# A change to a kernel

A Trainium2 kernel in raw Bass. Each change is traced through the code before it is run; then its result is given, and at the end why.

## The inputs

From the reference program:

~~~python
kernel_name = 'mk_flamingo_gated_d2_seqx_r8_be4e16'
~~~

The reference program's inputs, by name, type and shape:

~~~text
x: float32 [4, 512, 128]
ctx_1024: float32 [4, 77, 128]
mask_SxS2_ik0: int32 [512, 77]
g_xattn: float32 [2]
g_ffn: float32 [2]
L0_xattn_Wq: float32 [128, 128]
L0_xattn_Wkv: float32 [128, 256]
L0_xattn_Wo: float32 [128, 128]
L0_xattn_bo: float32 [128]
L0_ffn_Wr: float32 [128, 8]
L0_ffn_br: float32 [8]
L0_ffn_W1: float32 [8, 128, 256]
L0_ffn_b1: float32 [8, 256]
L0_ffn_W2: float32 [8, 256, 128]
L0_ffn_b2: float32 [8, 128]
L1_xattn_Wq: float32 [128, 128]
L1_xattn_bq: float32 [128]
L1_xattn_Wk: float32 [128, 128]
L1_xattn_bk: float32 [128]
L1_xattn_Wv: float32 [128, 128]
L1_xattn_bv: float32 [128]
L1_xattn_Wo: float32 [128, 128]
L1_xattn_bo: float32 [128]
L1_ffn_w_gate: float32 [8, 128]
L1_ffn_w_gate_proj: float32 [8, 256, 128]
L1_ffn_w_up_proj: float32 [8, 256, 128]
L1_ffn_w_down_proj: float32 [8, 128, 256]
~~~

## The kernel

This version passes the check below. Parts that the changes do not touch are left out, as marked.

~~~python
from contextlib import ExitStack
import concourse.bass as bass
from concourse import mybir
F32 = mybir.dt.float32
F32R = mybir.dt.float32r
BF16 = mybir.dt.bfloat16
I32 = mybir.dt.int32
ALU = mybir.AluOpType
ACT = mybir.ActivationFunctionType
AX = mybir.AxisListType
P = 128
D = 128
LAYERS = 2
NB, SEQ, KEYS = 4, 512, 77
TPB = SEQ // P
# ... lines 16 to 18 left out
GROUPS, HPG = 4, 4
GK = HPG * KEYS
KT = 3
KROWS = 103
KSIZE = [min(KROWS, GK - KROWS * j) for j in range(KT)]
NS = KT * GROUPS
SCALE = float(HD) ** -0.5
EPS = 1e-5
E, HID = 8, 256
HC = HID // P
# ... lines 29 to 31 left out
SHORT = 4
# ... lines 33 to 36 left out
BLOCKS = REGION // P
DUMMY = E * BLOCKS
PAY = D + 2
FW = [2 * HID + D + HC, 3 * HID]
NOROW = 1 << 20
C_ID, C_COS, C_SIN = 0, P, P + SEQ
C_HM = C_SIN + SEQ
C_HMV = C_HM + HPG
C_U = C_HMV + KT * 32
C_DESC = C_U + P
C_EB = C_DESC + E
C_K128 = C_EB + E
# ... lines 49 to 54 stand in the diff
W_BQ = W_BR + E
W_BK = W_BQ + 1
W_END = W_BK + 1
SCORE_BANKS, RING = 2, 3
# ... lines 59 to 67 left out
FRONT = {"results", "stats", "normalise", "turn", "project", "high", "low"}
SECOND_FRONT = 6
LAST = NS * (NB - 1)
# ... lines 71 to 78 stand in the diff
    return [b for b in range(NB) if (SECOND_FRONT if b == 1 and stage in FRONT else NS * b) + AT[stage] == k]
def max_units(k):
    found = []
    for b in range(NB):
        i = k - NS * b - MAX_FIRST
        if 0 <= i < len(MAX_UNITS):
            found += [(b, sum(MAX_UNITS[:i]) + u) for u in range(MAX_UNITS[i])]
    return found
def bcast(ap, axis, n):
    ap = ap.unsqueeze(axis)
# ... lines 89 to 95 stand in the diff
            return ctx.enter_context(nc.sbuf_tensor(name, shape, dt))
        def pb(name):
            return ctx.enter_context(nc.psum_tensor(name, [P, 512], F32))
# ... lines 99 to 106 stand in the diff
        ident = cst[:, C_ID:C_ID + P]
        cos, sin = cst[:, C_COS:C_COS + SEQ], cst[:, C_SIN:C_SIN + SEQ]
        hm = cst[:, C_HM:C_HM + HPG]
        hmv = cst[:, C_HMV:C_HMV + KT * 32].rearrange("p (j c) -> p j c", j=KT)
        desc, ebase = cst[:, C_DESC:C_DESC + E], cst[:, C_EB:C_EB + E]
        probs = [sb(f"probs{i}", [P, NS, SEQ]) for i in range(2)]
        spare = [probs[i][:, :, :].rearrange("p s c -> p (s c)") for i in range(2)]
        augf = spare[1][:, 0:GROUPS * GK]
        aug = sb("aug", [P, GROUPS, GK], F32R)
# ... lines 116 to 121 stand in the diff
        w = [sb(f"w{l}", [P, W_END]) for l in range(LAYERS)]
        prefix16 = sb("prefix16", [P, P], BF16)
# ... lines 124 to 130 stand in the diff
        ks_by_head = ks[:, :, :, :].rearrange("p g b c -> p (g b) c")
        vb = sb("vb", [P, KT, NB, D])
        tgbo = [sb(f"tgbo{l}", [P, D]) for l in range(LAYERS)]
# ... lines 134 to 137 left out
        nrm = sb("nrm", [P, TPB, D])
        nT = sb("nT", [P, SEQ])
        qr1 = sb("qr1", [P, SEQ])
        qr2 = sb("qr2", [P, SEQ])
        qhl = [sb(f"qhl{i}", [P, SEQ], F32R) for i in range(2)]
        qs = [sb(f"qs{i}", [P, GROUPS, SEQ], F32R) for i in range(3)]
        negm = sb("negm", [P, TPB, HEADS])
        negmh = sb("negmh", [P, TPB, HEADS], F32R)
        augt = [sb(f"augt{l}", [P, TPB, P]) for l in range(LAYERS)]
        augT = [sb(f"augT{i}", [P, SEQ], F32R) for i in range(2)]
        maskT = sb("maskT", [P, SEQ], F32R)
# ... lines 149 to 185 left out
        meta = [sb(f"meta{l}", [1, 2, FT[l]], I32) for l in range(LAYERS)]
        pad_row = sb("pad_row", [1, E])
        pad_at = [sb(f"pad_at{l}", [1, E], I32) for l in range(LAYERS)]
        xt = [sb(f"xt{i}", [P, PAY])[:, :] for i in range(SHORT)] + [spare[1][:, (8 + i) * SEQ:(8 + i) * SEQ + PAY] for i in range(SLOTS - SHORT)]
# ... lines 190 to 195 left out
        yb = [qr1[:, i * D:(i + 1) * D] for i in range(SHORT)]
        yo = [sb(f"yo{i}", [P, D]) for i in range(SHORT)]
        yin = [[sb(f"yin{b}", [P, SEQ])[:, :] for b in range(NB)], [probs[1][:, b, :] for b in range(NB)]]
        ps_s = [pb(f"ps_s{i}") for i in range(SCORE_BANKS)]
        ps_a = [pb(f"ps_a{i}") for i in range(RING)]
        ps_t = pb("ps_t")
        ps_n = pb("ps_n")
        ps_d = pb("ps_d")
# ... lines 204 to 224 stand in the diff
        rdx_ok = sem("rdx_ok")
        den_tr, rd_ok, rd_tr, att_ok = sem("den_tr"), sem("rd_ok"), sem("rd_tr"), sem("att_ok")
        xb_ok = sem("xb_ok")
        var2, rstd2_ok, nrm2_ok, pay_tr, nT2_ok = sem("var2"), sem("rstd2_ok"), sem("nrm2_ok"), sem("pay_tr"), sem("nT2_ok")
        pay2_ok = sem("pay2_ok")
        sh_ok, ex_ok, ohs_ok, slot_ok, scattered = sem("sh_ok"), sem("ex_ok"), sem("ohs_ok"), sem("slot_ok"), sem("scattered")
        meta_ok = sem("meta_ok")
        s_dve, s_act, s_pool = sem("s_dve"), sem("s_act"), sem("s_pool")
        def per_layer(name):
            return [sem(f"{name}{l}") for l in range(LAYERS)]
        f_ld = [[sem(f"f_ld{l}_{i}") for i in range(SLOTS)] for l in range(LAYERS)]
        f_xtr, f_xT, f_up, f_hid, f_dn = map(per_layer, ("f_xtr", "f_xT", "f_up", "f_hid", "f_dn"))
        f_th, f_y, f_silu, f_turn = map(per_layer, ("f_th", "f_y", "f_silu", "f_turn"))
        f_put = [[sem(f"f_put{l}_{i}") for i in range(SHORT)] for l in range(LAYERS)]
        y_ld = [[[sem(f"y_ld{l}_{b}_{c}") for c in range(CHOICES[l])] for b in range(NB)] for l in range(LAYERS)]
        x_ok, o_put = sem("x_ok"), sem("o_put")
        block = ctx.enter_context(nc.Block())
        def score_tile(s):
            return s // GROUPS, s % GROUPS
# ... lines 244 to 250 left out
            body(0, True)
            with eng.Fori(1, FT[l] // SLOTS) as r:
                body(r, False)
# ... lines 254 to 287 stand in the diff
                    def offsets(row, last):
                        _, values = nc.values_load_multi_w_load_instructions(
                            meta[l][0:1, row, bass.ds(r * SLOTS, SLOTS)], engines=(mybir.EngineType.SP,), min_val=0, max_val=last,
                            skip_runtime_bounds_check_because="plan clamps it")
                        return values
                    weights_at, rows_from = offsets(0, (E - 1) * P * FW[l]), offsets(1, DUMMY * P * PAY)
                    def load_weights(i):
                        sp.dma_start(fw[i][:, 0:FW[l]], f_in[l].rearrange("e p f -> (e p f)")[bass.ds(weights_at[i], P * FW[l])].rearrange("(p f) -> p f", p=P)).then_inc(f_ld[l][i], 16)
                    def load_rows(i):
                        sp.dma_start(xt[i], routed[l].rearrange("k c -> (k c)")[bass.ds(rows_from[i], P * PAY)].rearrange("(p c) -> p c", p=P)).then_inc(f_ld[l][i], 16)
# ... lines 298 to 300 left out
                    if first:
                        sp.wait_ge(scattered, 16 * sum(CHOICES[:l + 1]) * NT)
                        sp.wait_ge(padded[l], 16 * (E + 1))
                    for i in range(SLOTS):
                        if not first:
                            sp.wait_ge(f_y[l], (r - 1) * SLOTS + i + 1)
                            sp.sem_inc(f_turn[l], 1)
# ... lines 308 to 310 left out
                rounds(sp, l, body)
            def load_results(l):
                for i in range(SHORT):
                    sp.wait_ge(f_put[l][i], 16 * (FT[l] // SHORT))
                for b in range(NB):
                    for c in range(CHOICES[l]):
                        src = expert_out[l][c * TOKENS + b * SEQ:c * TOKENS + (b + 1) * SEQ, :].rearrange("(t p) d -> p t d", p=P)
                        if l and not c:
                            sp.wait_ge(x_ok, b + 1)
# ... lines 320 to 335 stand in the diff
                sp.wait_ge(x_ok, NB + b + 1)
                sp.dma_start(out[:, b * TPB:(b + 1) * TPB, :], x[:, b * TPB:(b + 1) * TPB, :]).then_inc(o_put, 16)
            sp.wait_ge(o_put, 16 * NB)
        @block.gpsimd
        def _(pool):
            chain = Count()
# ... lines 342 to 347 stand in the diff
                nc.gpsimd.memset(augt[l][:, :, :], 0.0)
                nc.gpsimd.memset(run[l][:, 0, :], 0.0)
            nc.gpsimd.memset(rows_at[0][:, :], 0).then_inc(s_const, 1)
            def power(var, ve_, rstd_, done, n):
                pool.wait_ge(var, n + 1)
                link(nc.gpsimd.tensor_scalar(ve_[:, :], (mv if var is var1 else mv2)[:, :, 1], EPS, None, ALU.add))
                nc.gpsimd.tensor_tensor(rstd_[:, :], ve_[:, :], half[:, :], ALU.pow).then_inc(done, 1)
            def add_q(n):
                pool.wait_ge(rot_ok, n + 1)
                if n:
                    pool.wait_ge(ql_ok, n)
                nc.gpsimd.tensor_tensor(qr1[:, :], qr1[:, :], qr2[:, :], ALU.add).then_inc(q_ok, 1)
            def add_bias(n):
                l, b = divmod(n, NB)
                pool.wait_ge(s_tgbo, l + 1)
                pool.wait_ge(nrm_ok, n + 1)
                xb = x[:, b * TPB:(b + 1) * TPB, :]
                nc.gpsimd.tensor_tensor(xb, xb, bcast(tgbo[l][:, :], 1, TPB), ALU.add).then_inc(xb_ok, 1)
# ... lines 366 to 376 left out
            def second_copy(n):
                b = n % NB
                pool.wait_ge(nrm2_ok, n + 1)
                nc.gpsimd.tensor_copy(pay[1][:, b * TPB:(b + 1) * TPB, 0:D], pay[0][:, b * TPB:(b + 1) * TPB, 0:D]).then_inc(pay2_ok, 1)
# ... lines 381 to 409 left out
                put_tiles(l)
        @block.scalar
        def _(act):
# ... lines 413 to 430 stand in the diff
                if n >= 2:
                    act.wait_ge(sc_full, NS * (n - 1))
                nc.scalar.activation(augT[n % 2][:, :], ps_t[:, :], ACT.Copy).then_inc(augT_ok, 1)
            def exps(n, s):
                j, g = score_tile(s)
                act.wait_ge(sc_full, NS * n + s + 1)
                if n >= 2 and s == 0:
                    act.wait_ge(pv_ok, KT * (n - 1))
                nc.scalar.activation(probs[n % 2][0:KSIZE[j], s, :], ps_s[(NS * n + s) % SCORE_BANKS][0:KSIZE[j], :], ACT.Exp, scale=SCALE).then_inc(exp_ok, 1)
            def copy_nd(n):
                act.wait_ge(pv_ok, KT * (n + 1))
                if n:
                    act.wait_ge(att_ok, n)
                nc.scalar.activation(dens[:, :], ps_d[:, :], ACT.Copy).then_inc(nd_ok, 1)
                nc.scalar.activation(nums[:, :], ps_n[:, :], ACT.Copy).then_inc(nd_ok, 1)
            def widen_rd(n):
# ... lines 447 to 449 left out
                nc.scalar.activation(rdx[:, :].rearrange("p (q d) -> p q d", d=HD),
                                     bcast(rd[:, :, :].rearrange("p t h -> p (t h)"), 2, HD), ACT.Copy).then_inc(rdx_ok, 1)
            def copy_nT2(n):
                act.wait_ge(pay_tr, n + 1)
                nc.scalar.activation(nT2[:, :], ps_t[:, :], ACT.Copy).then_inc(nT2_ok, 1)
            def route_exp(n):
                act.wait_ge(sh_ok, n + 1)
                if n < NB:
# ... lines 458 to 465 stand in the diff
                    last = nc.scalar.activation(ks_by_head[:, :, h * KEYS:(h + 1) * KEYS], ksp.rearrange("p (q k) -> p q k", k=KEYS),
                                                ACT.Copy, scale=hm[:, h:h + 1])
                last.then_inc(ks_ok, 1)
            def pad_rows(l):
                act.wait_ge(pad_ok, l + 1)
                _, offsets = nc.values_load_multi_w_load_instructions(
                    pad_at[l][0:1, :], engines=(mybir.EngineType.Activation,), min_val=0, max_val=(DUMMY - 1) * P * PAY,
                    skip_runtime_bounds_check_because="no expert has more rows than there are tokens")
                for e in range(E):
                    at = offsets[e]
                    act.dma_start(routed[l].rearrange("k c -> (k c)")[bass.ds(at, P * PAY)].rearrange("(p c) -> p c", p=P), pad[:, :]).then_inc(padded[l], 16)
            def relu(l, i, count, first):
# ... lines 478 to 480 left out
                for c in range(HC):
                    last = nc.scalar.activation(hid[i % SHORT][:, c, :], up_bank[i % SHORT][:, c * P:(c + 1) * P], ACT.Relu,
                                                bias=fw[i][:, FW[0] - HC + c:FW[0] - HC + c + 1])
                last.then_inc(f_hid[l], 1)
# ... lines 485 to 489 left out
            def tiles_act(l):
                def body(r, first):
                    for i in range(SLOTS):
                        j = r * SLOTS + i
                        if l:
# ... lines 495 to 497 left out
                            nc.scalar.activation(xT[i % SHORT][:, :], ps_a[i % 2][:, 0:P], ACT.Copy).then_inc(f_xT[l], 1)
# ... lines 499 to 505 left out
            for l in range(LAYERS):
                n0 = NB * l
                for k in STEPS:
                    if 0 <= k < NB * NS:
                        exps(n0 + k // NS, k % NS)
# ... lines 511 to 516 stand in the diff
                        high_q(n0 + b)
                        if n0 + b == 0:
                            act.wait_ge(ld_aug, 16)
                            nc.scalar.activation(aug[:, :, :].rearrange("p g k -> p (g k)"), augf, ACT.Copy).then_inc(s_aug, 1)
# ... lines 521 to 525 left out
                        widen_rd(n0 + b)
                    for b in due("turn2", k):
                        copy_nT2(n0 + b)
# ... lines 529 to 534 stand in the diff
                tiles_act(l)
        @block.tensor
        def _(pe):
            unit = Count()
            reader = []
            def ring():
                u = unit.next()
                if u >= RING:
# ... lines 543 to 553 stand in the diff
                    last = nc.tensor.matmul(bank[0:KSIZE[j], b * D:(b + 1) * D], src, w[l][:, W_V:W_V + D], start=True, stop=True)
                last.then_inc(ring_full, 1)
            def transposes(src, done, read, value):
# ... lines 557 to 559 left out
                for i in range(TPB):
                    last = nc.tensor.transpose(ps_t[:, i * P:(i + 1) * P], src(i), ident)
                last.then_inc(done, 1)
            def project(n):
                pe.wait_ge(nT_ok, n + 1)
                for c in ((W_Q, W_QR) if n < NB else (W_Q,)):
                    nc.tensor.matmul(ring()[:, :], w[n // NB][:, c:c + D], nT[:, :], start=True, stop=True).then_inc(ring_full, 1)
            def front(n):
                pe.wait_ge(nrm_ok, n + 1)
# ... lines 569 to 579 stand in the diff
                        pe.wait_ge(maskT_ok, 1)
                    nc.tensor.matmul(bank[:, 0:GK], maskT[:, i * P:(i + 1) * P], aug[:, g, :], start=True, stop=False)
                nc.tensor.matmul(bank[:, 0:GK], qs[n % 3][:, g, i * P:(i + 1) * P], ks[:, g, b, :], start=not l, stop=True).then_inc(ring_full, 1)
# ... lines 583 to 585 left out
            def scores(n, s):
                l, b = divmod(n, NB)
                j, g = score_tile(s)
                k = NS * n + s
# ... lines 590 to 593 left out
                if k >= SCORE_BANKS:
                    pe.wait_ge(exp_ok, k - SCORE_BANKS + 1)
                bank = ps_s[k % SCORE_BANKS][0:KSIZE[j], :]
                lo, hi = KROWS * j, KROWS * j + KSIZE[j]
                nc.tensor.matmul(bank, ks[:, g, b, lo:hi], qs[n % 3][:, g, :], start=True, stop=False)
                nc.tensor.matmul(bank, aug[:, g, lo:hi], augT[n % 2][:, :], start=False, stop=True).then_inc(sc_full, 1)
            def weigh(n, j):
                l, b = divmod(n, NB)
                pe.wait_ge(exp_ok, NS * n + GROUPS * (j + 1))
                if j == 0:
                    if b == 0:
                        pe.wait_ge(s_vb, KT * (l + 1))
# ... lines 606 to 608 left out
                for bank, lhs in ((ps_n, lambda g: vb[0:kk, j, b, 32 * g:32 * g + 32]), (ps_d, lambda g: hmv[0:kk, j, :])):
                    for g in range(GROUPS):
                        last = nc.tensor.matmul(bank[32 * g:32 * g + 32, :], lhs(g), probs[n % 2][0:kk, j * GROUPS + g, :],
                                                start=j == 0, stop=j == KT - 1)
                last.then_inc(pv_ok, 1)
# ... lines 614 to 619 left out
            def output(n):
                pe.wait_ge(att_ok, n + 1)
                bank = ring()
                for i in range(TPB):
                    last = nc.tensor.matmul(bank[:, i * D:(i + 1) * D], att[:, i * P:(i + 1) * P], w[n // NB][:, W_O:W_O + D], start=True, stop=True)
                last.then_inc(ring_full, 1)
# ... lines 626 to 628 left out
            def router(n):
                pe.wait_ge(nT2_ok, n + 1)
                bank = ring()
                for i in range(TPB):
                    last = nc.tensor.matmul(bank[:, i * E:(i + 1) * E], nT2[:, i * P:(i + 1) * P], w[n // NB][:, W_R:W_R + E], start=True, stop=True)
                last.then_inc(ring_full, 1)
            def ranks(n):
# ... lines 636 to 639 left out
                bank = ring()
# ... lines 641 to 645 left out
                nc.tensor.matmul(bank[:, 0:TPB * E], ones16[:, :], bcast(run[l][:, b, :], 1, TPB), start=False, stop=True).then_inc(ring_full, 1)
            def totals(l):
                pe.wait_ge(run_ok, NB * (l + 1))
                nc.tensor.matmul(ring()[:, 0:E], ones16[:, :], run[l][:, NB, :], start=True, stop=True).then_inc(ring_full, 1)
            def tiles_pe(l):
                chunks = 2 * HC if l else HC
                dn0 = chunks * P
                def up(i, count):
                    pe.wait_ge(f_xT[l], count)
                    for c in range(chunks):
                        last = nc.tensor.matmul(up_bank[i % SHORT][:, c * P:(c + 1) * P], fw[i][:, c * P:(c + 1) * P], xT[i % SHORT][:, :], start=True, stop=True)
                    last.then_inc(f_up[l], 1)
                def down(i, count, first):
# ... lines 659 to 661 left out
                    for c in range(HC):
                        last = nc.tensor.matmul(down_bank[i % 2][:, 0:D], hid[i % SHORT][:, c, :], fw[i][:, dn0 + c * D:dn0 + (c + 1) * D], start=c == 0, stop=c == HC - 1)
                    last.then_inc(f_dn[l], 1)
                def body(r, first):
                    for i in range(SLOTS):
# ... lines 667 to 670 left out
                        nc.tensor.transpose(ps_a[i % 2][:, 0:P], xt[i][:, 0:D], ident).then_inc(f_xtr[l], 1)
                        if not (first and i < LAG_UP):
                            up((i - LAG_UP) % SLOTS, j + 1 - LAG_UP)
                        if not (first and i < LAG_DOWN):
                            down((i - LAG_DOWN) % SLOTS, j + 1 - LAG_DOWN, first and i < LAG_DOWN + 2)
                rounds(pe, l, body)
# ... lines 677 to 683 stand in the diff
                    if 0 <= k < NB * NS:
                        scores(n0 + k // NS, k % NS)
                    for b, u in max_units(k):
# ... lines 687 to 696 left out
                        project(n0 + b)
                    for b in due("output", k):
                        output(n0 + b)
# ... lines 700 to 705 stand in the diff
                    if l == 0 and k == MASK_AT:
                        pe.wait_ge(s_masked, 1)
                        transposes(lambda i: augt[1][:, i, :], mask_tr, maskT_ok, 1)
# ... lines 709 to 714 left out
                    for j in range(KT):
# ... lines 716 to 720 left out
        def _(dve):
# ... lines 722 to 725 left out
            def ring():
                u = unit.next()
                dve.wait_ge(ring_full, u + 1)
                return ps_a[u % RING]
            def keys(l):
                wl = w[l]
                shape = "p (b k) -> p b k"
                a = ring()[:, 0:NB * KEYS]
                if l == 0:
                    nc.vector.tensor_tensor(kr1[:, :].rearrange(shape, b=NB), a.rearrange(shape, b=NB), bcast(cos[:, 0:KEYS], 1, NB),
                                            ALU.mult).then_inc(ring_used, 1)
                    a = ring()[:, 0:NB * KEYS]
                    nc.vector.tensor_tensor(kr2[:, :].rearrange(shape, b=NB), a.rearrange(shape, b=NB), bcast(sin[:, 0:KEYS], 1, NB),
                                            ALU.mult).then_inc(ring_used, 1)
                    dve.wait_ge(ring_used, unit.n)
                    link(nc.vector.tensor_tensor(kr1[:, :], kr1[:, :], kr2[:, :], ALU.add))
                else:
# ... lines 743 to 749 stand in the diff
                nc.vector.tensor_scalar(tgbo[l][:, :], wl[:, W_BO:W_BO + D], tg[:, 2 * l:2 * l + 1], None, ALU.mult).then_inc(s_tgbo, 1)
            def values(l, j):
                kk = KSIZE[j]
                a = ring()
                if l:
                    dve.wait_ge(pv_ok, KT * NB * l)
                dst = vb[0:kk, j, :, :].rearrange("p b (g c) -> p (b g) c", g=GROUPS)
                link(nc.vector.tensor_tensor(vtmp[j][0:kk, :].rearrange("p (b c) -> p b c", b=NB), a[0:kk, :].rearrange("p (b c) -> p b c", b=NB),
# ... lines 758 to 765 stand in the diff
                    last = nc.vector.tensor_scalar(ks_by_head[:, :, h * KEYS:(h + 1) * KEYS], ksp.rearrange("p (q k) -> p q k", k=KEYS),
                                                   hm[:, h:h + 1], None, ALU.mult)
                last.then_inc(ks_ok, 1)
            def set_up():
                dve.wait_ge(ld_c, 16)
                nc.vector.tensor_copy(prefix16[:, :], cst[:, C_U:C_U + P])
                dve.wait_ge(ld_m, 16)
                dve.wait_ge(s_const, 1)
                nc.vector.tensor_scalar(augt[1][:, :, AUG_KEY:AUG_KEY + KEYS], maski[:, :, :], 0.0, MASKED, ALU.is_equal, ALU.mult).then_inc(s_masked, 1)
            def statistics(src, st_, mv_, done):
                for i in range(TPB):
                    last = nc.vector.bn_stats(st_[:, i, :], src[:, i, :])
                link(last)
                for i in range(TPB):
                    last = nc.vector.bn_aggr(mv_[:, i, :], st_[:, i, :])
                last.then_inc(done, 1)
            def normalise(src, dst, mv_, rstd_, done):
                for i in range(TPB):
                    last = nc.vector.tensor_scalar(dst(i), src[:, i, :], mv_[:, i, 0:1], rstd_[:, i:i + 1], ALU.subtract, ALU.mult)
                last.then_inc(done, 1)
# ... lines 786 to 788 left out
            def front_stats(n):
                if n < NB:
                    dve.wait_ge(ld_x[n], 16)
# ... lines 792 to 800 left out
            def rotate(n):
                wl = w[n // NB]
                if n:
                    dve.wait_ge(ql_ok, n)
                a = ring()
                if n < NB:
                    nc.vector.tensor_tensor(qr1[:, :], a[:, :], cos, ALU.mult).then_inc(ring_used, 1)
                    a = ring()
                    nc.vector.tensor_tensor(qr2[:, :], a[:, :], sin, ALU.mult).then_inc(ring_used, 1)
                    dve.wait_ge(ring_used, unit.n)
                    dve.sem_inc(rot_ok, 1)
                else:
                    nc.vector.tensor_scalar(qr1[:, :], a[:, :], wl[:, W_BQ:W_BQ + 1], None, ALU.add).then_inc(ring_used, 1)
                    dve.wait_ge(ring_used, unit.n)
                    dve.sem_inc(q_ok, 1)
# ... lines 816 to 826 stand in the diff
            def split_max(n):
                l = n // NB
                at = augt[l]
# ... lines 830 to 845 left out
            def weigh_out(n):
                dve.wait_ge(rd_tr, n + 1)
                dve.wait_ge(nd_ok, 2 * n + 2)
                nc.vector.tensor_tensor(att[:, :], ps_t[:, :], nums[:, :], ALU.mult).then_inc(att_ok, 1)
            def residual(n):
# ... lines 851 to 853 left out
                nc.vector.scalar_tensor_tensor(xs(n).rearrange("p t c -> p (t c)"), a[:, :], tg[:, 2 * l:2 * l + 1],
                                               xs(n).rearrange("p t c -> p (t c)"), ALU.mult, ALU.add).then_inc(ring_used, 1)
# ... lines 856 to 867 left out
            def choose(n):
                l, b = divmod(n, NB)
                a = ring()
                link(nc.vector.tensor_tensor(lg[:, :, :], a[:, 0:TPB * E].rearrange("p (t e) -> p t e", t=TPB),
                                             bcast(w[l][:, W_BR:W_BR + E], 1, TPB), ALU.add))
                dve.sem_inc(ring_used, 1)
                best(lg, mx[0], oh[0])
                if l == 0:
                    nc.vector.tensor_tensor(shifted[:, :, :], lg[:, :, :], bcast(mx[0][:, :], 2, E), ALU.subtract).then_inc(sh_ok, 1)
                    link(nc.vector.tensor_copy(ohs[:, :, :], oh[0][:, :, :]))
                    src = oh[0]
                else:
                    link(nc.vector.scalar_tensor_tensor(lg2[:, :, :], oh[0][:, :, :], MASKED, lg[:, :, :], ALU.mult, ALU.add))
# ... lines 881 to 884 left out
                dve.sem_inc(ohs_ok, 1)
                link(nc.vector.tensor_reduce(tally[:, :], src[:, :, :].rearrange("p t e -> p e t"), AX.X, ALU.add))
                nc.vector.tensor_tensor(run[l][:, b + 1, :], run[l][:, b, :], tally[:, :], ALU.add).then_inc(run_ok, 1)
# ... lines 888 to 894 stand in the diff
                l, b = divmod(n, NB)
                now = slice(b * TPB, (b + 1) * TPB)
                scale = tg[:, 2 * l + 1:2 * l + 2]
                gcol = [pay[c][:, now, D + 1] for c in range(2)]
                picked, row = (wt, lg2), (slotf, wm)
                dve.wait_ge(ex_ok, n + 1)
                a = ring()
# ... lines 902 to 905 left out
                link(nc.vector.tensor_tensor(rk[:, :, :], a[:, 0:TPB * E].rearrange("p (t e) -> p t e", t=TPB), bcast(ebase, 1, TPB), ALU.add))
                dve.sem_inc(ring_used, 1)
                nc.vector.reciprocal(ginv[:, :], (re if l else se)[:, :])
                for c in range(CHOICES[l]):
                    last = nc.vector.tensor_tensor(picked[c][:, :, :], rk[:, :, :], oh[c][:, :, :], ALU.mult)
                link(last)
                nc.vector.tensor_scalar(gcol[0], ginv[:, :], scale, 0.5 if l else 1.0, ALU.mult, ALU.mult)
                for c in range(CHOICES[l]):
                    last = nc.vector.tensor_reduce(row[c][:, :], picked[c][:, :, :], AX.X, ALU.add)
# ... lines 915 to 917 left out
                for c in range(CHOICES[l]):
                    last = nc.vector.tensor_copy(slot[c][:, now], row[c][:, :])
                last.then_inc(slot_ok, 1)
            def plan(l):
# ... lines 922 to 924 left out
                nc.vector.tensor_scalar(pad_at[l][:, :], pad_row[:, :], float(PAY), None, ALU.mult).then_inc(pad_ok, 1)
# ... lines 926 to 938 left out
                nc.vector.tensor_scalar(meta[l][0:1, 1, :], bj[0:1, 0:nt], float(DUMMY), float(P * PAY), ALU.min, ALU.mult).then_inc(meta_ok, 1)
            def tiles_dve(l):
                def hidden(i, count, first):
                    dve.wait_ge(f_th[l], count)
                    bank = up_bank[i % SHORT]
                    nc.vector.scalar_tensor_tensor(silu[i % 2], tanhs[i % 2], 1.0, bank[:, 0:HID], ALU.add, ALU.mult).then_inc(f_silu[l], 1)
# ... lines 945 to 947 left out
                    nc.vector.tensor_tensor(hid[i % SHORT].rearrange("p c t -> p (c t)"), silu[i % 2], bank[:, HID:2 * HID], ALU.mult).then_inc(f_hid[l], 1)
                def finish(i, count, put):
# ... lines 950 to 954 left out
                    if l == 0:
                        nc.vector.tensor_tensor(yb[i % SHORT], src, fw[i][:, 2 * HID:2 * HID + D], ALU.add).then_inc(f_th[l], 1)
                        dve.wait_ge(f_th[l], count)
                        src = yb[i % SHORT]
                    nc.vector.tensor_scalar(yo[i % SHORT][:, :], src, xt[i][:, D + 1:D + 2], None, ALU.mult).then_inc(f_y[l], 1)
# ... lines 960 to 977 left out
            def add_results(l, b):
                dst = xs(b).rearrange("p t c -> p (t c)")
                for c in range(CHOICES[l]):
                    dve.wait_ge(y_ld[l][b][c], 16)
                    last = nc.vector.tensor_tensor(dst, dst, yin[c][b], ALU.add)
                    if c < CHOICES[l] - 1:
                        link(last)
                last.then_inc(x_ok, 1)
            for l in range(LAYERS):
                n0 = NB * l
                for k in STEPS:
# ... lines 989 to 1003 left out
                        residual(n0 + b)
                    for kl in range(LAYERS):
                        if l == 0 and k == KEYS_AT[kl]:
# ... lines 1007 to 1014 stand in the diff
                        if l == 0 and k == BLOCKS_AT[kl] and kl == 0:
                            mask_keys(kl)
# ... lines 1017 to 1039 left out
def _constants():
# ... lines 1041 to 1068 left out
    pad = np.zeros((P, PAY), np.float32)
    pad[:, D] = np.full(P, NOROW, np.int32).view(np.float32)
    return c, aug.reshape(P, -1), ids, pad
def kernel(**a):
# ... lines 1073 to 1077 left out
    rows = lambda v: np.broadcast_to(v[None, :], (P, v.shape[0]))
    col = lambda v: v[:, None]
    zero = np.zeros(D, np.float32)
    def attention(wq, wk, wv, wo, bq, bk, bv, bo, wr, br):
        return np.ascontiguousarray(np.concatenate(
            [wq, wq[:, half_turned], wk, wk[:, half_turned], wv, wo, rows(bv), rows(bo), wr, rows(br),
             col(bq), col(bk)], 1))
    wkv = a["L0_xattn_Wkv"]
    w0 = attention(a["L0_xattn_Wq"], wkv[:, :D], wkv[:, D:], a["L0_xattn_Wo"], zero, zero, zero, a["L0_xattn_bo"],
                   a["L0_ffn_Wr"], a["L0_ffn_br"])
    w1 = attention(a["L1_xattn_Wq"], a["L1_xattn_Wk"], a["L1_xattn_Wv"], a["L1_xattn_Wo"], a["L1_xattn_bq"], a["L1_xattn_bk"],
                   a["L1_xattn_bv"], a["L1_xattn_bo"], a["L1_ffn_w_gate"].T, np.zeros(E, np.float32))
    by_chunk = lambda m: m.reshape(E, HC, P, D).transpose(0, 2, 1, 3).reshape(E, P, HC * D)
    f0 = np.ascontiguousarray(np.concatenate(
        [a["L0_ffn_W1"], by_chunk(a["L0_ffn_W2"]), np.broadcast_to(a["L0_ffn_b2"][:, None, :], (E, P, D)),
         a["L0_ffn_b1"].reshape(E, HC, P).transpose(0, 2, 1)], 2))
    f1 = np.ascontiguousarray(np.concatenate(
        [a["L1_ffn_w_gate_proj"].transpose(0, 2, 1), a["L1_ffn_w_up_proj"].transpose(0, 2, 1),
         by_chunk(a["L1_ffn_w_down_proj"].transpose(0, 2, 1))], 2))
    const, aug, ids, pad = _constants()
# ... lines 1098 to 1103 stand in the diff
        "const_in": const, "aug_in": aug, "ids_in": ids, "pad_in": pad,
    }
    nc = bacc.Bacc("TRN2", target_bir_lowering=False, num_devices=1)
    aps = {k: nc.dram_tensor(k, v.shape, mybir.dt.from_np(v.dtype), kind="ExternalInput").ap() for k, v in arrays.items()}
    out = nc.dram_tensor("out", (P, NT, D), F32, kind="ExternalOutput").ap()
    two_layers(nc, **aps, out=out)
    r = run_bass_kernel_spmd(nc, [arrays], core_ids=[0])
    got = r.results[0]["out"]
    return np.ascontiguousarray(got.transpose(1, 0, 2).reshape(NB, SEQ, D))
~~~

## The check

Each version is built for the chip and then run in the instruction-level simulator with its race detector on. The run must end, and the outputs must be finite and agree with the reference within bounds. A version can fail by a data race, a semaphore race, a deadlock, NaN or inf, wrong values, a read of memory that it has not written, or a refusal by the build. The simulator fills memory that was never written with NaN and refuses most reads of bytes that still belong to an earlier tile.

## Change 1, to the kernel above

~~~diff
--- before.py
+++ after.py
@@ -49,6 +49,7 @@
 C_LT = C_K128 + NT
 C_J = C_LT + E * E
 C_END = C_J + max(FT)
+C_FRONT = P
 W_Q, W_QR, W_K, W_KR, W_V, W_O, W_BV, W_BO = [D * i for i in range(8)]
 W_R = 8 * D
 W_BR = W_R + E
@@ -71,8 +72,9 @@
 LAST = NS * (NB - 1)
 STEPS = range(AT["results"], LAST + AT["scatter3"] + 1)
 KEYS_AT = [-21, LAST + 12]
-VALUES_AT = [[-17, -16, -15], [LAST + 17, LAST + 20, LAST + 21]]
-BLOCKS_AT = [-14, LAST + 27]
+KEYS_SPREAD_AT = [-18, LAST + 24]
+VALUES_AT = [[-2, -1, 0], [LAST + 17, LAST + 20, LAST + 21]]
+BLOCKS_AT = [-17, LAST + 27]
 SET_UP_AT = -14
 MASK_AT = -5
 def due(stage, k):
@@ -89,7 +91,7 @@
     shape = list(ap.shape)
     shape[axis] = n
     return ap.broadcast_to(shape)
-def two_layers(nc, x_in, ctx_in, mask_in, gates_in, w0_in, w1_in, f0_in, f1_in, const_in, aug_in, ids_in, pad_in, out):
+def two_layers(nc, x_in, ctx_in, ctxk_in, mask_in, gates_in, w0_in, w1_in, f0_in, f1_in, const_in, aug_in, ids_in, pad_in, out):
     w_in, f_in = [w0_in, w1_in], [f0_in, f1_in]
     with ExitStack() as ctx:
         def sb(name, shape, dt=F32):
@@ -99,8 +101,6 @@
         def sem(name):
             return ctx.enter_context(nc.semaphore(name))
         routed = [nc.dram_tensor(f"routed{l}", (DUMMY * P + P, PAY), F32, kind="Internal").ap() for l in range(LAYERS)]
-        q_rows = nc.dram_tensor("q_rows", (LAYERS * NB, GROUPS, 2, 32, SEQ), F32, kind="Internal").ap()
-        k_rows = nc.dram_tensor("k_rows", (LAYERS, GROUPS, 4, 32, NB * KEYS), F32, kind="Internal").ap()
         expert_out = [nc.dram_tensor(f"expert_out{l}", (CHOICES[l] * TOKENS, D), F32, kind="Internal").ap() for l in range(LAYERS)]
         x = sb("x", [P, NT, D])
         cst = sb("cst", [P, C_END])
@@ -116,6 +116,7 @@
         ids = sb("ids", [P, 2, NT], I32)
         pad = sb("pad", [P, PAY])
         cx4 = sb("cx4", [P, NB, HPG, KEYS])
+        select = sb("select", [P, 2, GROUPS, 4, 32], F32R)
         maski = sb("maski", [P, TPB, KEYS], I32)
         gates = sb("gates", [P, 4])
         tg = sb("tg", [P, 4])
@@ -124,7 +125,6 @@
         ones16 = sb("ones16", [P, P], BF16)
         half = sb("half", [P, TPB])
         kr1 = sb("kr1", [P, NB * KEYS])
-        kr2 = sb("kr2", [P, NB * KEYS])
         khl = [sb(f"khl{i}", [P, NB * KEYS], F32R) for i in range(2)]
         ksp = spare[1][:, GROUPS * GK:2 * GROUPS * GK]
         ks = sb("ks", [P, GROUPS, NB, GK], F32R)
@@ -204,21 +204,25 @@
         up_bank = [*ps_s, *ps_a[2:], ps_t]
         down_bank = [ps_n, ps_d]
         vtmp = yin[0]
+        kr2, cxk = yin[0][2][:, 0:NB * KEYS], yin[0][3][:, 0:NB * KEYS]
         ld_x = [sem(f"ld_x{b}") for b in range(NB)]
         ld_m = sem("ld_m")
         ld_i, ld_g = sem("ld_i"), sem("ld_g")
-        ld_c, ld_k, ld_aug = sem("ld_c"), sem("ld_k"), sem("ld_aug")
+        ld_id, ld_c, ld_k, ld_kv, ld_aug = sem("ld_id"), sem("ld_c"), sem("ld_k"), sem("ld_kv"), sem("ld_aug")
         ld_w = [sem(f"ld_w{l}") for l in range(LAYERS)]
+        ld_qk = sem("ld_qk")
+        ld_pad = sem("ld_pad")
+        s_select = sem("s_select")
         padded = [sem(f"padded{l}") for l in range(LAYERS)]
         s_aug, s_tanh, s_const, s_masked = sem("s_aug"), sem("s_tanh"), sem("s_const"), sem("s_masked")
         s_tgbo = sem("s_tgbo")
         ring_full, ring_used = sem("ring_full"), sem("ring_used")
-        k_split, k_put, kspread, ks_ok, q_put = sem("k_split"), sem("k_put"), sem("kspread"), sem("ks_ok"), [sem(f"q_put{i}") for i in range(2)]
+        k_split, k_full, k_even, k_odd, ks_ok = sem("k_split"), sem("k_full"), sem("k_even"), sem("k_odd"), sem("ks_ok")
         pad_ok = sem("pad_ok")
         run_ok = sem("run_ok")
         s_vb = sem("s_vb")
         var1, rstd1_ok, nrm_ok, nrmT_ok, nT_ok = sem("var1"), sem("rstd1_ok"), sem("nrm_ok"), sem("nrmT_ok"), sem("nT_ok")
-        rot_ok, q_ok, qh_ok, ql_ok, qspread = sem("rot_ok"), sem("q_ok"), sem("qh_ok"), sem("ql_ok"), [sem(f"qspread{i}") for i in range(3)]
+        rot_ok, q_ok, qh_ok, ql_ok, qspread = sem("rot_ok"), sem("q_ok"), sem("qh_ok"), sem("ql_ok"), [[sem(f"qspread{i}_{g}") for g in range(GROUPS)] for i in range(3)]
         augt_ok, augt_tr, augT_ok = sem("augt_ok"), sem("augt_tr"), sem("augT_ok")
         mask_tr, maskT_ok = sem("mask_tr"), sem("maskT_ok")
         sc_full, exp_ok, pv_ok, nd_ok = sem("sc_full"), sem("exp_ok"), sem("pv_ok"), sem("nd_ok")
@@ -254,34 +258,29 @@
         @block.sync
         def _(sp):
             sp.dma_start(x[:, 0:TPB, :], x_in[:, 0:TPB, :]).then_inc(ld_x[0], 16)
-            sp.dma_start(cst[:, :], const_in).then_inc(ld_c, 16)
-            sp.dma_start(w[0][:, :], w_in[0]).then_inc(ld_w[0], 16)
-            sp.dma_start(cx4[:, :, :, :], ctx_in).then_inc(ld_k, 16)
+            sp.dma_start(cst[:, 0:C_FRONT], const_in[:, 0:C_FRONT]).then_inc(ld_id, 16)
+            sp.dma_start(cxk[:, :], ctxk_in).then_inc(ld_k, 16)
+            sp.dma_start(w[0][:, 0:W_V], w_in[0][:, 0:W_V]).then_inc(ld_qk, 16)
+            sp.dma_start(cst[:, C_FRONT:C_END], const_in[:, C_FRONT:C_END]).then_inc(ld_c, 16)
+            sp.dma_start(x[:, TPB:2 * TPB, :], x_in[:, TPB:2 * TPB, :]).then_inc(ld_x[1], 16)
+            sp.dma_start(w[0][:, W_V:W_END], w_in[0][:, W_V:W_END]).then_inc(ld_w[0], 16)
+            sp.dma_start(augf, aug_in).then_inc(ld_aug, 16)
+            sp.dma_start(cx4[:, :, :, :], ctx_in).then_inc(ld_kv, 16)
+            sp.dma_start(maski[:, :, :], mask_in).then_inc(ld_m, 16)
+            for b in range(2, NB):
+                sp.dma_start(x[:, b * TPB:(b + 1) * TPB, :], x_in[:, b * TPB:(b + 1) * TPB, :]).then_inc(ld_x[b], 16)
             sp.dma_start(ids[:, :, :], ids_in).then_inc(ld_i, 16)
-            sp.dma_start(maski[:, :, :], mask_in).then_inc(ld_m, 16)
-            for b in range(1, NB):
-                sp.dma_start(x[:, b * TPB:(b + 1) * TPB, :], x_in[:, b * TPB:(b + 1) * TPB, :]).then_inc(ld_x[b], 16)
-            def put_k(l):
-                sp.wait_ge(k_split, l + 1)
-                for c in range(4):
-                    sp.dma_start(k_rows[l, :, c, :, :], khl[c // 2][:, :].bitcast(F32)).then_inc(k_put, 16)
-            def take_k(l):
-                sp.wait_ge(k_put, 64 * (l + 1))
-                if l:
-                    sp.wait_ge(pv_ok, KT * NB * l)
-                sp.dma_start(ksp.rearrange("p (g k) -> p g k", g=GROUPS), k_rows[l].rearrange("g c r k -> (c r) g k")).then_inc(kspread, 16)
-            def put_q(n):
-                for half, ready in enumerate((qh_ok, ql_ok)):
-                    sp.wait_ge(ready, n + 1)
-                    sp.dma_start(q_rows[n, :, half, :, :], qhl[half][:, :].bitcast(F32)).then_inc(q_put[half], 16)
-            def take_q(n):
+            sp.dma_start(pad[:, :], pad_in).then_inc(ld_pad, 16)
+            def spread_q(n):
                 if n >= 3:
                     sp.wait_ge(sc_full, NS * (n - 2))
-                for half in range(2):
-                    sp.wait_ge(q_put[half], 16 * (n + 1))
-                    for c in range(2):
-                        rows = 64 * c + 32 * half
-                        sp.dma_start(qs[n % 3][rows:rows + 32, :, :].bitcast(F32), q_rows[n, :, half, :, :].rearrange("g r k -> r g k")).then_inc(qspread[n % 3], 16)
+                for g in range(GROUPS):
+                    for half, ready in enumerate((qh_ok, ql_ok)):
+                        if g == 0:
+                            sp.wait_ge(ready, n + 1)
+                        for c in range(2):
+                            rows = 64 * c + 32 * half
+                            sp.dma_start(qs[n % 3][rows:rows + 32, g, :].bitcast(F32), qhl[half][32 * g:32 * g + 32, :].bitcast(F32)).then_inc(qspread[n % 3][g], 16)
             def load_tiles(l):
                 sp.wait_ge(meta_ok, l + 1)
                 def body(r, first):
@@ -320,16 +319,9 @@
                         sp.dma_start(yin[c][b].rearrange("p (t c) -> p t c", c=D), src).then_inc(y_ld[l][b][c], 16)
             for l in range(LAYERS):
                 for b in range(NB):
-                    if l == 0 and b == 0:
-                        put_k(0)
-                        take_k(0)
-                    put_q(NB * l + b)
-                    take_q(NB * l + b)
+                    spread_q(NB * l + b)
                     if l == 0 and b == 1:
                         sp.dma_start(w[1][:, :], w_in[1]).then_inc(ld_w[1], 16)
-                if l == 0:
-                    put_k(1)
-                    take_k(1)
                 load_tiles(l)
                 load_results(l)
             for b in range(NB):
@@ -342,6 +334,7 @@
             def link(ins):
                 ins.then_inc(s_pool, 1)
                 pool.wait_ge(s_pool, chain.next() + 1)
+            nc.gpsimd.memset(select[:, :, :, :, :].bitcast(F32), 0.0).then_inc(s_select, 1)
             nc.gpsimd.memset(half[:, :], -0.5)
             nc.gpsimd.memset(ones16[:, :], 1.0)
             for l in range(LAYERS):
@@ -413,18 +406,22 @@
             act.dma_start(gates[:, :], gates_in).then_inc(ld_g, 16)
             act.wait_ge(ld_g, 16)
             nc.scalar.activation(tg[:, :], gates[:, :], ACT.Tanh).then_inc(s_tanh, 1)
-            act.dma_start(pad[:, :], pad_in).then_inc(ld_i, 16)
-            act.dma_start(augf, aug_in).then_inc(ld_aug, 16)
-            act.wait_ge(ld_i, 32)
-            for l in range(LAYERS):
-                act.dma_start(routed[l][DUMMY * P:(DUMMY + 1) * P, :], pad[:, :]).then_inc(padded[l], 16)
+            act.wait_ge(s_select, 1)
+            act.wait_ge(ld_id, 16)
+            for c in range(2):
+                nc.scalar.activation(select[:, c, :, 2 * c:2 * c + 2, :], bcast(ident.rearrange("p (g r) -> p g r", g=GROUPS), 2, 2), ACT.Copy).then_inc(s_select, 1)
+            def dummy_rows():
+                act.wait_ge(ld_pad, 16)
+                for l in range(LAYERS):
+                    act.dma_start(routed[l][DUMMY * P:(DUMMY + 1) * P, :], pad[:, :]).then_inc(padded[l], 16)
             def copy_nT(n):
                 act.wait_ge(nrmT_ok, n + 1)
                 nc.scalar.activation(nT[:, :], ps_t[:, :], ACT.Copy).then_inc(nT_ok, 1)
             def high_q(n):
                 act.wait_ge(q_ok, n + 1)
                 if n:
-                    act.wait_ge(q_put[0], 16 * n)
+                    for g in range(GROUPS):
+                        act.wait_ge(qspread[(n - 1) % 3][g], 64 * ((n - 1) // 3 + 1))
                 nc.scalar.activation(qhl[0][:, :], qr1[:, :], ACT.Copy).then_inc(qh_ok, 1)
             def copy_augT(n):
                 act.wait_ge(augt_tr, n + 1)
@@ -458,8 +455,15 @@
                     nc.scalar.activation(expd[:, :, :], shifted[:, :, :], ACT.Exp).then_inc(ex_ok, 1)
                 else:
                     nc.scalar.activation(se[:, :], shifted[:, :, 0], ACT.Exp).then_inc(ex_ok, 1)
+            def take_keys(l):
+                if l:
+                    act.wait_ge(pv_ok, KT * NB * l)
+                for g in range(0, GROUPS, 2):
+                    act.wait_ge(k_full, GROUPS * l + g + 1)
+                    nc.scalar.activation(ksp[:, g * NB * KEYS:(g + 1) * NB * KEYS], ps_s[0][:, 0:NB * KEYS], ACT.Copy).then_inc(k_even, 1)
             def mask_keys(l):
-                act.wait_ge(kspread, 16 * (l + 1))
+                act.wait_ge(k_even, 2 * (l + 1))
+                act.wait_ge(k_odd, 2 * (l + 1))
                 if l:
                     act.wait_ge(sc_full, NS * NB * l)
                 for h in range(HPG // 2):
@@ -511,6 +515,7 @@
                     if l == 0 and k == MASK_AT:
                         act.wait_ge(mask_tr, 1)
                         nc.scalar.activation(maskT[:, :], ps_t[:, :], ACT.Copy).then_inc(maskT_ok, 1)
+                        dummy_rows()
                     for b in due("turn", k):
                         copy_nT(n0 + b)
                     for b in due("high", k):
@@ -529,6 +534,8 @@
                     for b in due("route_exp", k):
                         route_exp(n0 + b)
                     for kl in range(LAYERS):
+                        if l == 0 and k == KEYS_SPREAD_AT[kl]:
+                            take_keys(kl)
                         if l == 0 and k == BLOCKS_AT[kl]:
                             mask_keys(kl)
                 pad_rows(l)
@@ -543,11 +550,28 @@
                     pe.wait_ge(ring_used, u - RING + 1)
                 return ps_a[u % RING]
             def keys(l):
-                pe.wait_ge(ld_w[l], 16)
+                pe.wait_ge(ld_w[l] if l else ld_qk, 16)
                 pe.wait_ge(ld_k, 16)
                 for c in ((W_K,) if l else (W_K, W_KR)):
-                    nc.tensor.matmul(ring()[:, 0:NB * KEYS], w[l][:, c:c + D], cx4[:, :, 0, :], start=True, stop=True).then_inc(ring_full, 1)
+                    nc.tensor.matmul(ring()[:, 0:NB * KEYS], w[l][:, c:c + D], cxk[:, :], start=True, stop=True).then_inc(ring_full, 1)
+            def spread_keys(l):
+                pe.wait_ge(k_split, l + 1)
+                if l:
+                    pe.wait_ge(exp_ok, NS * NB * l)
+                else:
+                    pe.wait_ge(s_select, 3)
+                for g in range(GROUPS):
+                    if g >= 2:
+                        pe.wait_ge((k_even, k_odd)[g % 2], 2 * l + 1)
+                    bank = ps_s[g % 2][:, 0:NB * KEYS]
+                    for c in range(2):
+                        last = nc.tensor.matmul(bank, select[:, c, g, :, :].rearrange("p c r -> p (c r)"), khl[c][:, :], start=c == 0, stop=c == 1)
+                    last.then_inc(k_full, 1)
             def values(l, j):
+                if l == 0 and j == 0:
+                    pe.wait_ge(ld_w[0], 16)
+                    pe.wait_ge(ld_kv, 16)
+                    pe.wait_ge(ld_c, 16)
                 bank = ring()
                 for b in range(NB):
                     src = cx4[:, b, :, :].rearrange("p h k -> p (h k)")[:, KROWS * j:KROWS * j + KSIZE[j]]
@@ -569,11 +593,11 @@
                 transposes(lambda i: nrm[:, i, :], nrmT_ok, nT_ok, n + 1)
             def scores_for_max(n, u):
                 l, b = divmod(n, NB)
-                i, g = divmod(u, GROUPS)
-                if u == 0:
-                    pe.wait_ge(qspread[n % 3], 64 * (n // 3 + 1))
-                    if b == 0:
-                        pe.wait_ge(ks_ok, 2 * (l + 1))
+                g, i = divmod(u, TPB)
+                if u == 0 and b == 0:
+                    pe.wait_ge(ks_ok, 2 * (l + 1))
+                if i == 0:
+                    pe.wait_ge(qspread[n % 3][g], 64 * (n // 3 + 1))
                 bank = ring()
                 if l:
                     if n == NB and u == 0:
@@ -677,7 +701,7 @@
                 up(SLOTS - 1, FT[l])
                 for i in range(SLOTS - LAG_DOWN, SLOTS):
                     down(i, FT[l] - SLOTS + i + 1, False)
-            pe.wait_ge(ld_c, 16)
+            pe.wait_ge(ld_id, 16)
             for l in range(LAYERS):
                 n0 = NB * l
                 for k in STEPS:
@@ -700,6 +724,8 @@
                     for kl in range(LAYERS):
                         if l == 0 and k == KEYS_AT[kl]:
                             keys(kl)
+                        if l == 0 and k == KEYS_SPREAD_AT[kl]:
+                            spread_keys(kl)
                         for j in range(KT):
                             if l == 0 and k == VALUES_AT[kl][j]:
                                 values(kl, j)
@@ -743,7 +769,7 @@
                     nc.vector.tensor_scalar(kr1[:, :], a, wl[:, W_BK:W_BK + 1], None, ALU.add).then_inc(ring_used, 1)
                     dve.wait_ge(ring_used, unit.n)
                 if l:
-                    dve.wait_ge(k_put, 64 * l)
+                    dve.wait_ge(k_full, GROUPS * l)
                 link(nc.vector.tensor_copy(khl[0][:, :], kr1[:, :]))
                 link(nc.vector.tensor_tensor(khl[1][:, :], kr1[:, :], khl[0][:, :].bitcast(F32), ALU.subtract))
                 dve.sem_inc(k_split, 1)
@@ -758,8 +784,15 @@
                                              bcast(w[l][0:kk, W_BV:W_BV + D], 1, NB), ALU.add))
                 dve.sem_inc(ring_used, 1)
                 nc.vector.tensor_tensor(dst, vtmp[j][0:kk, :].rearrange("p (q c) -> p q c", c=32), bcast(hmv[0:kk, j, :], 1, NB * GROUPS), ALU.mult).then_inc(s_vb, 1)
+            def take_keys(l):
+                if l:
+                    dve.wait_ge(pv_ok, KT * NB * l)
+                for g in range(1, GROUPS, 2):
+                    dve.wait_ge(k_full, GROUPS * l + g + 1)
+                    nc.vector.tensor_copy(ksp[:, g * NB * KEYS:(g + 1) * NB * KEYS], ps_s[1][:, 0:NB * KEYS]).then_inc(k_odd, 1)
             def mask_keys(l):
-                dve.wait_ge(kspread, 16 * (l + 1))
+                dve.wait_ge(k_even, 2 * (l + 1))
+                dve.wait_ge(k_odd, 2 * (l + 1))
                 if l:
                     dve.wait_ge(sc_full, NS * NB * l)
                 for h in range(HPG // 2, HPG):
@@ -816,11 +849,9 @@
             def low_q(n):
                 dve.wait_ge(qh_ok, n + 1)
                 dve.wait_ge(q_ok, n + 1)
-                if n:
-                    dve.wait_ge(q_put[1], 16 * n)
                 nc.vector.tensor_tensor(qhl[1][:, :], qr1[:, :], qhl[0][:, :].bitcast(F32), ALU.subtract).then_inc(ql_ok, 1)
             def maxima(n, u):
-                i, g = divmod(u, GROUPS)
+                g, i = divmod(u, TPB)
                 a = ring()
                 nc.vector.tensor_reduce(negm[:, i, g * HPG:(g + 1) * HPG], a[:, 0:GK].rearrange("p (h k) -> p h k", h=HPG),
                                         AX.X, ALU.max, negate=True).then_inc(ring_used, 1)
@@ -888,7 +919,7 @@
             def label(n):
                 l, b = divmod(n, NB)
                 if n == 0:
-                    dve.wait_ge(ld_i, 32)
+                    dve.wait_ge(ld_i, 16)
                 for c in range(CHOICES[l]):
                     nc.vector.tensor_copy(pay[c][:, b * TPB:(b + 1) * TPB, D].bitcast(I32), ids[:, c, b * TPB:(b + 1) * TPB])
             def gate_and_slots(n):
@@ -1007,8 +1038,10 @@
                             if kl == 0:
                                 dve.wait_ge(s_tanh, 1)
                                 dve.wait_ge(ld_c, 16)
-                            dve.wait_ge(ld_w[kl], 16)
+                            dve.wait_ge(ld_w[kl] if kl else ld_qk, 16)
                             keys(kl)
+                        if l == 0 and k == KEYS_SPREAD_AT[kl]:
+                            take_keys(kl)
                         for j in range(KT):
                             if l == 0 and k == VALUES_AT[kl][j]:
                                 values(kl, j)
@@ -1098,6 +1131,7 @@
     arrays = {
         "x_in": np.ascontiguousarray(a["x"].reshape(NT, P, D).transpose(1, 0, 2)),
         "ctx_in": np.ascontiguousarray(np.broadcast_to(a["ctx_1024"].transpose(2, 0, 1)[:, :, None, :], (P, NB, HPG, KEYS))),
+        "ctxk_in": np.ascontiguousarray(a["ctx_1024"].transpose(2, 0, 1).reshape(P, NB * KEYS)),
         "mask_in": np.ascontiguousarray(a["mask_SxS2_ik0"].reshape(TPB, P, KEYS).transpose(1, 0, 2)),
         "gates_in": np.ascontiguousarray(rows(np.concatenate([a["g_xattn"][:1], a["g_ffn"][:1], a["g_xattn"][1:], a["g_ffn"][1:]]))),
         "w0_in": w0, "w1_in": w1, "f0_in": f0, "f1_in": f1,
~~~

### Trace

1. Inventory, in diff order.
   - C_FRONT=128. KEYS_SPREAD_AT is new, VALUES_AT[0] moves to -2..0, and BLOCKS_AT[0] moves to -17.
   - There is a new input ctxk_in. The DRAM tensors q_rows and k_rows go.
   - A new tile select [P,2,4,4,32] appears. kr2 becomes part of yin[0][2], and cxk becomes part of yin[0][3].
   - Semaphores added: ld_id, ld_kv, ld_qk, ld_pad, s_select, k_full, k_even, k_odd, and qspread per group. k_put, kspread and q_put are removed.
   - SP: the loads of cst and w[0] are each split in two, and spread_q goes directly SBUF to SBUF.
   - Pool: memset of select.
   - ACT: fills select, gains dummy_rows and take_keys, and has a new wait in high_q.
   - PE: keys waits ld_qk, spread_keys uses ps_s, values has added waits, and scores_for_max swaps its loops.
   - DVE: keys waits k_full, take_keys is new, low_q loses its wait, maxima swaps its indices, and label waits 16. The caller waits ld_qk.
   - Host: ctxk_in.

2. The ident split. PE starts at ld_id, and ident is cst[:, 0:128], which is exactly the first DMA. ACT waits ld_id before it fills select. On DVE, cos and sin are read in keys(0) after `dve.wait_ge(ld_c, 16)`. ACT's hm read in mask_keys(0) follows k_odd, which DVE raises only after its own ld_c wait. The split of cst holds in these places.

3. The select contents. For c=0, slots 0:2 hold the identity block, and for c=1, slots 2:4 do. The source ident as [p,4,32], unsqueezed at axis 2 with n=2, is [P,4,2,32], matching the destination. The memset raises s_select to 1 and the two activations raise it to 3, the count PE waits for. Output row 32q+r of group g is khl[q//2][32g+r], the same layout that `khl[c // 2]` through k_rows gave. Each group is start on c=0 and stop on c=1 over the same columns, so the has_written bits are handled.

4. Banks in spread_keys. g=0 uses ps_s[0] and g=1 uses ps_s[1]. g=2 waits k_even>=1 and g=3 waits k_odd>=1, so each earlier read is finished. For l=1 the thresholds become 3, and exp_ok>=48 clears the score readers. Step LAST+24=60 is past the last score step, 47. ACT reads only ps_s[0] and DVE only ps_s[1], so no two readers share a bank. The next writer of ps_s[0] is behind ks_ok, which is behind both k_even and k_odd.

5. ksp. take_keys writes four pieces of 308 columns, 1232 in all, beyond augf's 1232. Layer 1 waits pv_ok>=12, so weigh has finished with probs[1]. Both mask_keys wait for both counters at 2(l+1). This agrees.

6. The aliases kr2 and cxk. kr2 needs 308 of 512 columns of yin[0][2], which is also vtmp[2]. keys(0) reads kr2 under link before values(0,2), on DVE as well. cxk is read last by keys(1) at step 48 of the layer 0 loop, and yin[0][3] is next loaded in load_results(0) after f_put, which needs expert tiles that PE runs later. No overlap.

7. spread_q. Each qspread[i][g] gets four DMAs, 64 per use, and both waiters ask for full multiples. high_q(n) waits for all four groups of n-1, low half included, and low_q(n) follows qh_ok, so dropping q_put[1] leaves qhl[1] protected. Reuse of qs waits on sc_full. The sources are plain partition slices 32g:32g+32, so no later dim steps partitions. In scores_for_max, g changes every TPB=4 units and maxima divides the same way.

8. pad and ids. ld_i now gets a single DMA and label waits 16. dummy_rows waits ld_pad, and pad_rows follows it on ACT. padded still totals 16(E+1).

9. The w[0] split needs each reader checked. Columns 0:512 arrive under ld_qk. Columns 512:W_END, holding W_V, W_O, W_BV, W_BO, W_R, W_BR, W_BQ and W_BK, arrive under ld_w[0]. PE's keys(0) reads W_K and W_KR, and project reads W_Q and W_QR: covered. values(0,0) on PE waits ld_w[0] and ld_kv, and DVE's read of W_BV in values follows ring_full from there.

10. What else does DVE's keys(0) read? The hunk at 743 to 749 ends at `dve.sem_inc(k_split, 1)`, and the next printed line, at the same indentation, is `nc.vector.tensor_scalar(tgbo[l][:, :], wl[:, W_BO:W_BO + D], tg[:, 2 * l:2 * l + 1], None, ALU.mult).then_inc(s_tgbo, 1)`. It belongs to keys and runs for l=0. W_BO=7*128=896, so it reads w[0][:, 896:1024], inside the second DMA's 512:W_END.

11. Which wait covers that read? Before keys(0) the caller waits s_tanh, ld_c and `dve.wait_ge(ld_w[kl] if kl else ld_qk, 16)`, that is ld_qk. Inside, the waits are ring_full for units from PE (which waited ld_qk, ld_k and ld_id), ring_used, and s_dve links. None descends from ld_w[0]. The second DMA is issued after cst's remainder and after x[1]. ld_c reaching 16 says nothing about it, since ld_c belongs to a DMA issued before it. DVE's other earlier printed waits, such as ld_x[0], do not reach it either, and PE's first ld_w[0] wait is at step -2, against -21 here.

12. Could an unseen line help? Lines 722 to 725 and 989 to 1003 are left out; nothing printed places a wait on ld_w[0] there, and the old caller had its own at this spot. So the DMA write of w[0][:, 512:W_END] and the DVE read of columns 896:1024 are unordered. Depending on timing, the bytes may also be unwritten and hold NaN. The missing order exists on every schedule.

13. Remaining places. select adds 4096 bytes and kr2 returns 1232; the full total cannot be formed. The memset through bitcast(F32) is an ordinary Pool SBUF write. No wait cycle shows: spread_keys(0) needs s_select from Pool and ACT start-up plus k_split, and the take_keys stand at the same step on both readers.

14. Weighing. The key spreading, bank reuse and query spreading all close. The split of w[0] leaves the bias read in DVE's keys(0) behind the wrong semaphore. The forecast is a race report on w0 between the DMA of its second part and the tgbo tensor_scalar; an unwritten read is the timing-dependent second candidate.

Verdict before the run: it fails with a data race (chance of passing: 5 in 100).

### Result

The version failed with a data race.

~~~text
RaceCondition: Single-core race (core 0)
READ(w0) without proper synchronization with prior op WRITE(w0) that updates ld_w0 to 16, but this READ only waited on ld_w0 >= 0. The prior op is SDMA packets on HWDGE queue of SP (qSPDynamicHW) engines 0,1,2,3,4,5,6,7,8,9,10,11,12,13,14,15 (#6 on engine 0).
Prior Instruction I-58 :  SP DMACopy out=[dt.float32@w0_set+512:[[1042, 128], [1, 530]]] in=[dt.float32@w0_in_set+512:[[1042, 128], [1, 530]]] queue=qSPDynamicHW mode=Copy oob_is_err=True cce_op=AluOpType.bypass single_packet=False ant_dge_precooked=True  update:S[ld_w0]+=16
Current Instruction I-3641 : DVE TensorScalarPtr out=[dt.float32@tgbo0_set:[[128, 128], [1, 128]]] in=[dt.float32@w0_set+896:[[1042, 128], [1, 128]], dt.float32@tg_set:[[4, 128], [1, 1]]] op0=AluOpType.mult reverse0=False op1=AluOpType.bypass reverse1=False apply_transpose=False is_tensor_scalar_addr=False is_scalar_tensor_tensor=False is_tensor_tensor_scan=False negate_second_output=False  update:S[s_tgbo]++1
~~~

## Trying a fix

Steps 10 and 11 found this: I-3641 reads w0 from column 896, inside I-58's 512 onward, with ld_w0 waited only to 0. A wait for 16 directly before the tgbo read supplies the order, and leaves the key split on ld_qk alone.

~~~diff
--- before.py
+++ after.py
@@ -774,4 +774,5 @@
                 link(nc.vector.tensor_tensor(khl[1][:, :], kr1[:, :], khl[0][:, :].bitcast(F32), ALU.subtract))
                 dve.sem_inc(k_split, 1)
+                dve.wait_ge(ld_w[l], 16)
                 nc.vector.tensor_scalar(tgbo[l][:, :], wl[:, W_BO:W_BO + D], tg[:, 2 * l:2 * l + 1], None, ALU.mult).then_inc(s_tgbo, 1)
             def values(l, j):
~~~

The tgbo read now follows the only DMA that raises ld_w[0], at its full count of 16. SP issues that DMA before any wait, so no cycle arises, and layer 1 merely repeats a wait already met. No space or count changes. The later W_BV and W_BR reads on DVE are covered too. What remains is a second fault that the race hid, in key spreading, ring order or a left-out line; the printed orders there close, so a pass is likely. Chance of passing: 84 in 100.

The patched version passed the check.

The run confirms that this one wait removes the race and that no second fault stops the check; the patched version was not run on a chip. It is a real cure, and the whole change stays. It also orders more than the read itself: DVE's later work, such as `take_keys(0)` at step -18, now stands behind the second part of `w[0]`. The product could likely stand later on DVE, after `mask_keys(0)`, with the same wait.

## Why change 1 failed

The deciding rule is on the Trainium skill's DMA page: only the full 16 means that a DMA's data landed, and completion is not FIFO per issuing engine; here the read only waited on `ld_w0 >= 0`. In the passing kernel one DMA filled all of `w[0]`, and the caller's `dve.wait_ge(ld_w[kl], 16)` covered it. A chip could read stale output bias there, so it is harmed too, depending on timing (not run).

The trace in hindsight. Steps 10 and 11 decided it, and both hold.

Step 4 is false in "The next writer of ps_s[0] is behind ks_ok". That fits layer 0 only. After `spread_keys(1)` the next writer is `up` of layer 0's tiles, through `up_bank = [*ps_s, ...]`, and its printed wait is `f_xT[l]`. An order likely comes through `pad_rows`, which ACT issues after `take_keys(1)` and whose `padded` SP awaits.

Step 12 looked at left-out lines; the message settles that they hold no such wait. The possible unwritten read it names has the same cause, and the patched version does not have it.

To carry over. When one load is split over two semaphores and a consumer's wait moves to the first part, list every column range that the consumer reads to its last line, small bias products at the end included, and match each to the semaphore of the DMA that writes it. A wait for that semaphore's full count before the read, on the consumer's engine or on an engine whose signal, sent after that wait, the consumer has awaited, supplies the order.
